# A change to a kernel

A Trainium2 kernel in raw Bass. Each change is traced through the code before it is run; then its result is given, and at the end why.

## The inputs

From the reference program:

~~~python
kernel_name = 'mk_flamingo_gated_d2_seqx_r2_5f9576'
~~~

The reference program's inputs, by name, type and shape:

~~~text
x: float32 [8, 100, 512]
ctx_1024: float32 [8, 722, 512]
mask_BxS2_ik0: int32 [8, 722]
g_xattn: float32 [2]
g_ffn: float32 [2]
L0_xattn_Wq: float32 [512, 512]
L0_xattn_bq: float32 [512]
L0_xattn_Wk: float32 [512, 512]
L0_xattn_bk: float32 [512]
L0_xattn_Wv: float32 [512, 512]
L0_xattn_bv: float32 [512]
L0_ffn_w1_w: float32 [2048, 512]
L0_ffn_w1_s: float32 [2048]
L0_ffn_w2_w: float32 [2048, 512]
L0_ffn_w2_s: float32 [2048]
L0_ffn_h1_w: float32 [2048, 2048]
L0_ffn_h1_s: float32 [2048]
L0_ffn_h2_w: float32 [2048, 2048]
L0_ffn_h2_s: float32 [2048]
L0_ffn_w3_w: float32 [512, 2048]
L0_ffn_w3_s: float32 [512]
L1_xattn_Wq: float32 [512, 512]
L1_xattn_bq: float32 [512]
L1_xattn_Wk: float32 [512, 512]
L1_xattn_bk: float32 [512]
L1_xattn_Wv: float32 [512, 512]
L1_xattn_bv: float32 [512]
L1_xattn_Wo: float32 [512, 512]
L1_xattn_bo: float32 [512]
L1_ffn_w_gate: float32 [2048, 512]
L1_ffn_w_up: float32 [2048, 512]
L1_ffn_w_down: float32 [512, 2048]
~~~

## The kernel

This version passes the check below. Parts that the changes do not touch are left out, as marked.

~~~python
from contextlib import ExitStack
import concourse.bass as bass
from concourse import mybir
F32 = mybir.dt.float32
F32R = mybir.dt.float32r
BF16 = mybir.dt.bfloat16
I32 = mybir.dt.int32
ALU = mybir.AluOpType
ACT = mybir.ActivationFunctionType
AX = mybir.AxisListType
MAXR = bass.bass_isa.ReduceOp.max
ADDR = bass.bass_isa.ReduceOp.add
B, S, D, T, H, W = 8, 100, 512, 722, 16, 32
N = B * S
HN = N // 2
KT = 6
KM = [128] * 5 + [T - 640]
SCALE = 1.0 / (32.0 ** 0.5)
# ... lines 19 to 23 left out
def raw32(ap):
    return ap.bitcast(F32)
# ... lines 26 to 28 left out
    def wait_ge(self, sem, value):
        if self.met.get(id(sem), 0) < value:
            self.eng.wait_ge(sem, value)
            self.met[id(sem)] = value
# ... lines 33 to 41 left out
HALF = [(0, 384), (384, T - 384)]
# ... lines 43 to 54 left out
def scaled_at(i):
    return i // 8 - 1 if i % 8 == 4 and i > 8 and i < NP else None
KEPT = 6
def out_at(i):
    return i // 8 - 1 if i in (14, 22, 30, 38, 46, 54, 61) else None
def turned_at(i):
# ... lines 61 to 72 stand in the diff
OUT_AT = {58 + i: i for i in range(TILES - 1)}
ROOTS = ((0, 1), (1, 3), (3, 6), (6, 7))
SCALED = ((0, 1), (1, 3), (3, 4), (4, 5), (5, 6), (6, 7))
def group_of(groups, n):
    return [n < n1 for _, n1 in groups].index(True)
JOBS, RINGS = list(FIRST), [list(FIRST), list(FIRST)]
# ... lines 79 to 148 left out
def flamingo_kernel(nc, t, out):
    top = ExitStack()
    with top:
# ... lines 152 to 167 left out
        X = [nc.dram_tensor(f"xs{i}", (B, S, D), F32, kind="Internal").ap() for i in range(2)]
        kd = nc.dram_tensor("kd", (4, 2, 128, T), F32, kind="Internal").ap()
        mrow = nc.dram_tensor("mrow", (B, 2, T), F32, kind="Internal").ap()
# ... lines 171 to 180 left out
        d_w = [sem(f"d_w{i}") for i in range(6)]
        d_x = sem("d_x")
        d_kd = [[sem(f"d_kd{h}{z}") for z in range(4)] for h in range(2)]
# ... lines 184 to 190 left out
        p_xt, p_job, p_q, p_sc, p_t, p_pv, p_res, p_xf, p_u, p_out, p_gu, p_tp, p_dn = (
            sem("p_" + n) for n in ("xt", "job", "q", "sc", "t", "pv", "res", "xf", "u", "out",
                                    "gu", "tp", "dn"))
        p_inv, p_low = sem("p_inv"), sem("p_low")
        a_g, a_wh, a_cx, a_xt, a_q, a_qh, a_job, a_exp, a_t, a_pv, a_fin = (
            sem("a_" + n) for n in ("g", "wh", "cx", "xt", "q", "qh", "job", "exp", "t", "pv", "fin"))
# ... lines 197 to 199 left out
        v_self, v_magic, v_sx, v_xn, v_wl, v_bq, v_xt, v_job, v_max, v_t, v_inv, v_sc, v_fin, v_cx = (
            sem("v_" + n) for n in ("self", "magic", "sx", "xn", "wl", "bq", "xt", "job", "max",
                                    "t", "inv", "sc", "fin", "cx"))
        v_x0, v_bias, v_low, v_xf, v_ul, v_part, v_clip, v_glu, v_hid, v_res, v_prj, v_st, v_id, v_scx, v_h, v_sch, v_hc, v_hq, v_out = (
            sem("v_" + n) for n in ("x0", "bias", "low", "xf", "ul", "part", "clip", "glu", "hid", "res", "prj", "st", "id",
                                    "scx", "h", "sch", "hc", "hq", "out"))
        g_ones, g_cx, g_ql, g_rx, g_low, g_tot = (sem("g_" + n) for n in ("ones", "cx", "ql", "rx", "low", "tot"))
        g_xf, g_ul, g_wh, g_mask, g_wl, g_rt, g_res = (
# ... lines 208 to 211 left out
        def at(name, place, shape, dt=F32):
            return nc.alloc_sbuf_tensor_at(name, shape, dt, offset=base + place)
# ... lines 214 to 216 left out
        PLACE = [dict(cx=0, wv=51200, P=42304, rx=99584, rr=101632, rs=101696, nmax=101824, wk=126976, V0=102400, V1=67584,
                      QS=178016, PT=23104, sum=97984, KS=154912, raw=143360, QT=190816, Qs=203616, kst=92160),
                 dict(cx=0, wv=23104, P=39488, rx=48160, rr=50208, rs=50272, nmax=50400, wk=51200, V0=92160, V1=67584,
                      QS=116736, PT=129536, sum=148736, KS=151552, raw=174656, QT=186208, Qs=199008, kst=202208)]
        for L in range(2):
            m, o = Room(), PLACE[L]
            rooms.append(m)
            m.cx = [at(f"cx{c}_{L}", o["cx"] + 11552 * i, [128, 4, T], F32R) for i, c in enumerate("hl")]
            m.wv = [at(f"wv{c}_{L}", o["wv"] + 8192 * i, [128, 4, D], F32R) for i, c in enumerate("hl")]
            m.P = at(f"P_{L}", o["P"], [128, 3, T])
            m.rx = at(f"rx_{L}", o["rx"], [128, H, W])
            m.rr = at(f"rr_{L}", o["rr"], [128, H])
            m.rs = at(f"rs_{L}", o["rs"], [128, 2 * H])
# ... lines 230 to 235 stand in the diff
            m.KS = at(f"KS_{L}", o["KS"], [98, 2, 4, T], F32R)
            m.raw = at(f"raw_{L}", o["raw"], [128, 4, T])
            m.QT = at(f"QT_{L}", o["QT"], [128, 4, N])
            m.Qs = [at(f"q{c}_{L}", o["Qs"] + 1600 * i, [128, 4, S], F32R) for i, c in enumerate("hl")]
            m.kst = [at(f"ks{c}_{L}", o["kst"] + 2912 * i, [128, T], F32R) for i, c in enumerate("hl")]
# ... lines 241 to 251 stand in the diff
        x0 = at("x0", 206912, [128, D])[0:S, :]
        act = [at(f"a{c}_f0", 51200 * i, [128, 16, N], F32R) for i, c in enumerate("hl")]
        wh = at("wh_f0", 102400, [128, 4, 1024], F32R)
        wl = at("wl_f0", 118784, [128, 4, 1024], F32R)
        raw = at("raw_f0", 135168, [128, 4, 1024])
        res = at("res_f0", 151552, [128, 16, N])
# ... lines 258 to 260 left out
        xf = [res_f[0:S, D * i:D * i + D] for i in range(B)]
        s3 = res_f[0:S, 8 * D:9 * D]
        tmp = at("tmp", 92160, [128, B, D])
# ... lines 264 to 269 left out
        wo = [at(f"wo{c}", 51200 + 8192 * i, [128, 4, D], F32R) for i, c in enumerate("hl")]
        xr = at("xr", 92160, [128, TILES, D])
        wos = at("wos", 174656, [128, 4, D])
        bo = at("bo1", 183296, [128, D])
        hs = at("hs", 151552, [128, 3, D])
        xq = at("xq", 157696, [128, 3, D], BF16)
        sg1 = at("sg1", 163104, [128, 3, D])
# ... lines 277 to 292 left out
        def kd_done(L, m):
            return 32 * (8 * L + m // 4 + 1)
# ... lines 295 to 304 left out
        def wait_ctx(w, L, b, half, k):
            if b == 0:
                w.wait_ge(v_cx, 8 * L + 4 * half + k + 1)
            else:
                w.wait_ge(g_cx, 56 * L + 8 * (b - 1) + 4 * half + k + 1)
        def wait_low_w(w, L, i):
# ... lines 311 to 317 stand in the diff
        def pair_of(i):
            return i // 8, i % 8 // 2, i % 2
        def scores_of(n):
            flat = ps[0:S, 0:3, :].rearrange("p a n -> p (a n)")
            off = (3 * 512 - T) * (n % 2)
            return flat[:, off:off + T]
# ... lines 324 to 333 left out
        def _(e):
            w = Waits(e)
            def attention(L):
                m = rooms[L]
                for k in range(4):
                    load_ctx(L, m, 0, 0, k)
                    load_w(L, m, k)
                for k in range(4):
                    load_ctx(L, m, 0, 1, k)
                if L == 0:
                    for b in range(4):
# ... lines 345 to 371 stand in the diff
                        load_w(L, m, i)
                    store_k(L, m, *K00[1:])
                    store_x(0)
                    store_k(L, m, *K01[1:])
                    store_x(1)
                    store_k(L, m, *K10[1:])
                    store_x(2)
                    store_k(L, m, *K11[1:])
                    store_x(3)
# ... lines 381 to 390 stand in the diff
                    for b in range(B):
                        w.wait_ge(d_xo[b], 32)
                    load_k(L, m, 0, 0)
                    spread_q(L, m, 0)
                    load_k(L, m, 0, 1)
                for k in range(4):
                    load_ctx(L, m, 1, 1, k)
                for i in range(NP):
                    b, p = divmod(i, 8)
                    if p in (0, 2):
                        load_k(L, m, b, 2 + p // 2)
# ... lines 402 to 405 left out
                    if p == 6 and b + 1 < B:
                        load_k(L, m, b + 1, 1)
                    if p == 3 and b + 1 < B:
                        spread_q(L, m, b + 1)
                    for j in beside(i):
                        if j[0] == "k":
                            store_k(L, m, *j[1:])
                    if p == 4 and b + 1 < B:
                        load_k(L, m, b + 1, 0)
# ... lines 415 to 437 left out
                    if p in (1, 5) and b + 2 < B:
                        for k in range(4):
                            load_ctx(L, m, b + 2, p // 4, k)
# ... lines 441 to 447 left out
            def fetch(item):
                r = FETCHED[item]
                if r >= 4:
                    w.wait_ge(a_raw, FREE_AT[FETCH[r - 4]] + 1)
                ap = weight(item[1]) if item[0] == "unit" else block_of(item[1])
                e.dma_start(raw[:, r % 4, :], ap).then_inc(d_raw[r % 4], 16)
# ... lines 454 to 460 stand in the diff
                b = ADDED[n]
                w.wait_ge(g_res, n + 1)
                e.dma_start(X[1][b], xf[b]).then_inc(d_xo[b], 16)
            def load_ctx(L, m, b, half, k):
                off, n = HALF[half]
                if b:
                    wait_ctx(w, L, b - 1, half, k)
                e.dma_start(m.raw[:, k, off:off + n], t["ctx"][b, k][:, off:off + n]).then_inc(d_ctx[half][k], 16)
            def store_k(L, m, b, g, half):
                n = 4 * b + g
                off, size = HALF[half]
                w.wait_ge(v_job, NJOB * L + JOB["k", b, g, half] + 1)
                if n >= 4:
# ... lines 474 to 480 stand in the diff
                if n >= 2:
                    w.wait_ge(p_sc, LAST * L + 4 * (n - 2) + 4)
                if L == 0:
                    e.dma_start(raw32(m.KS[96:98, z, :, :]),
                                mrow[b].unsqueeze(1).to_broadcast([2, 4, T])).then_inc(d_ks[z], 16)
                for half in range(2):
                    w.wait_ge(d_kd[half][n % 4], kd_done(L, n))
                for r, c in enumerate((0, 1, 0)):
                    e.dma_start(raw32(m.KS[32 * r:32 * r + 32, z, :, :]),
                                kd[n % 4, c].rearrange("(j p) n -> p j n", j=4)).then_inc(d_ks[z], 16)
            def spread_q(L, m, b):
# ... lines 492 to 497 left out
                for r, c in enumerate((0, 0, 1)):
                    for j in range(4):
                        to = m.QS[32 * r:32 * r + 32, z, :, :].rearrange("p (g j) q -> p g j q", j=4)[:, :, j, :]
                        e.dma_start(raw32(to), raw32(m.Qs[c][32 * j:32 * j + 32, :, :])).then_inc(d_qs[z], 16)
# ... lines 502 to 534 left out
        def _(e):
# ... lines 536 to 544 left out
            def attention(L):
                m = rooms[L]
                R = 98 if L == 0 else 96
                def job(j):
                    bank = ring_bank(L, j)
                    ring_free(j)
                    o = job_out(m, j, bank)
# ... lines 552 to 558 stand in the diff
                                ins = e.matmul(o, m.wk[x][:, k, 128 * j[2]:128 * j[2] + 128], m.cx[y][:, k, off:off + n],
                                               start=(k == 0 and c == 0), stop=(k == 3 and c == 2))
                            else:
                                kt = j[2]
                                ins = e.matmul(o, m.cx[y][:, k, 128 * kt:128 * kt + KM[kt]], m.wv[x][:, k, :],
                                               start=(k == 0 and c == 0), stop=(k == 3 and c == 2))
                    ins.then_inc(p_job, 1)
# ... lines 566 to 584 left out
                def scores(i):
# ... lines 586 to 596 left out
                    e.matmul(ps[0:S, 1, 0:T - 512], q[0], k[0][:, 512:T], start=True, stop=True)
                    e.matmul(ps[0:S, 1, 1024 - T:512], q[1], k[1][:, 0:T - 512], start=True, stop=True).then_inc(p_sc, 1)
                    e.matmul(ps[0:S, 2, :], q[1], k[1][:, T - 512:T], start=True, stop=True).then_inc(p_sc, 1)
                def turn(i):
                    w.wait_ge(a_exp, LAST * L + 2 * i + 2)
                    w.wait_ge(a_q, 8 * L + 8)
                    for x, bank in enumerate((3, 4, 6)):
                        if i:
                            w.wait_ge(v_t, 3 * (NP * L + i - 1) + x + 1)
                        for kt in (2 * x, 2 * x + 1):
                            for h in range(2):
                                o = 200 * (kt % 2) + S * h
                                ins = e.transpose(ps[0:KM[kt], bank, o:o + S],
                                                  m.P[0:S, (2 * i + h) % 3, 128 * kt:128 * kt + KM[kt]], ident[0:S, 0:S])
                        ins.then_inc(p_t, 1)
                def weigh(i):
                    b, g, pr = pair_of(i)
                    w.wait_ge(v_t, 3 * (NP * L + i) + 3)
                    w.wait_ge(v_job, NJOB * L + JOB["v", b, KT - 1] + 1)
                    ring_free(("pv", i))
                    o = ps[:, ring_bank(L, ("pv", i)), 0:4 * S]
                    for kt in range(KT):
                        r = KM[kt]
                        ins = e.matmul(o, m.V[b % 2][0:r, kt, g, 128 * pr:128 * pr + 128], m.PT[0:r, i % 2, :, kt, :],
                                       start=(kt == 0), stop=(kt == KT - 1))
# ... lines 622 to 651 left out
                    ins.then_inc(p_xf, 1)
                def turn_x(b):
                    if b >= 4:
                        w.wait_ge(p_q, 8 * L + 4)
                    turn_in((8 if L == 0 else 24) - 7 + b, b, m.xtile[b], v_xt, 8 * L, v_xn, p_xt)
                def query(half, groups=range(4)):
# ... lines 658 to 664 stand in the diff
                        elif L:
                            w.wait_ge(v_res, B)
                        i = 0
                        for k in range(4):
                            for x, y in PAIRS:
                                ins = e.matmul(ps[:, bank, 0:400], m.wq[x][:, k, 128 * g:128 * g + 128], m.xT[y][:, k, :],
                                               start=(i == 0), stop=(i == 11))
                                i += 1
                        ins.then_inc(p_q, 1)
                if L:
                    w.wait_ge(v_res, 1)
# ... lines 676 to 693 stand in the diff
                query(1, range(3))
                scores(0)
                query(1, [3])
                job(V4)
                def project(n):
                    z, r = n % 2, ROWS[n]
# ... lines 700 to 708 left out
                for i in range(NP):
# ... lines 710 to 718 left out
                    for j in beside(i):
                        job(j)
# ... lines 721 to 860 left out
            def inputs(u, n0, n1, last, ready, count):
# ... lines 862 to 872 left out
                if last:
                    ins.then_inc(p_u, 1)
            attention(0)
            for u in range(2, 16):
                w.wait_ge(v_glu, 2 * u - 2)
                products(u, [(k, [(ps[:, 4 * (u % 2) + 2 * x + half, 0:HN], (128 * (4 * x + k), 128 * (4 * x + k) + 128),
                                   (k, HN * half, HN * half + HN), False, k == 0, k == 3)
                                  for x in range(2) for half in range(2)]) for k in range(4)]).then_inc(p_u, 1)
            for u in range(16, 80):
# ... lines 882 to 889 left out
                products(u, [(8 * q + kk, [(ps[:, p + half, 0:HN], (128 * kk, 128 * kk + 128),
                                            (8 * q + kk, HN * half, HN * half + HN), False,
                                            q == 0 and i == 0, q == 1 and i == 7) for half in range(2)])
                             for i, kk in enumerate(order)]).then_inc(p_u, 1)
            w.wait_ge(a_gelu, 62)
            for u in range(80, 88):
                products(u, [(2 * (u - 80) + kk, [(ps[0:S, b, :], (512 * kk, 512 * kk + 512),
                                                   (2 * (u - 80) + kk, S * b, S * b + S), True,
                                                   u == 80 and kk == 0, u == 87 and kk == 1) for b in range(B)])
                             for kk in range(2)]).then_inc(p_u, 1)
            attention(1)
        @block.vector
        def _(e):
# ... lines 903 to 905 left out
            e.memset(magic[:, 1:2], -MAGIC).then_inc(v_magic, 1)
            e.memset(magic[:, 2:3], 1.0).then_inc(v_magic, 1)
            def turned(i, hi_sem, count, hi, lo, done):
                bank = ps[:, i % 2, 0:400].rearrange("p (k q) -> p k q", k=4)
                w.wait_ge(hi_sem, count)
# ... lines 911 to 917 stand in the diff
                    e.tensor_tensor(wlow[i // 4][1][:, k, :], m.stage[i % 6], raw32(wlow[i // 4][0][:, k, :]),
                                    ALU.subtract).then_inc(v_wl, 1)
                def low_ctx(half, k):
                    off, size = HALF[half]
                    w.wait_ge(a_cx, 64 * L + 4 * half + k + 1)
                    e.tensor_tensor(m.cx[1][:, k, off:off + size], m.raw[:, k, off:off + size],
                                    raw32(m.cx[0][:, k, off:off + size]), ALU.subtract).then_inc(v_cx, 1)
                def low_job(j):
                    o = job_out(m, j, ring_bank(L, j))
                    w.wait_ge(a_job, NJOB * L + JOB[j] + 1)
# ... lines 928 to 934 stand in the diff
                        e.tensor_tensor(low, o.rearrange("p (g r n) -> p g r n", g=4, r=2), raw32(high_columns(m, j)),
                                        ALU.subtract).then_inc(v_job, 1)
                def peak(n):
                    w.wait_ge(p_sc, LAST * L + n + 1)
                    if n >= 4:
# ... lines 940 to 942 left out
                def low_turned(i):
                    for x, bank in enumerate((3, 4, 6)):
                        hi, lo = (m.PT[:, i % 2, c, 2 * x:2 * x + 2, :] for c in range(2))
                        w.wait_ge(a_t, 3 * (NP * L + i) + x + 1)
                        e.tensor_tensor(lo, ps[:, bank, 0:400].rearrange("p (k n) -> p k n", k=2), raw32(hi),
                                        ALU.subtract).then_inc(v_t, 1)
                def low_weighed(i):
                    b, g, pr = pair_of(i)
                    hi = slice(64 * pr, 64 * pr + 64)
                    w.wait_ge(a_pv, NP * L + i + 1)
                    w.wait_ge(g_ql, 8 * L + b + 1)
                    me.then(e.tensor_tensor(m.sum[hi, :], ps[hi, ring_bank(L, ("pv", i)), 2 * S:4 * S], m.sum[hi, :], ALU.add))
                    me.settle()
                    for h in range(2):
                        to, lo = 64 * pr + 32 * h, 64 * (1 - pr) + 32 * h
                        e.tensor_tensor(m.QT[to:to + 32, g, S * b:S * b + S],
                                        ps[lo:lo + 32, ring_bank(L, ("pv", i)), S * h:S * h + S],
# ... lines 960 to 1033 left out
                def low_normal(b):
                    x = slice(S * b, S * b + S)
                    w.wait_ge(a_xf, b - KEPT + 1)
                    e.tensor_tensor(act[1][:, 0:4, x], ps[:, ring_bank(L, ("xn", b)), 0:400].rearrange("p (k q) -> p k q", k=4),
                                    raw32(act[0][:, 0:4, x]), ALU.subtract).then_inc(v_xf, 1)
# ... lines 1039 to 1044 left out
                def stats_x(b):
                    if L == 0:
                        w.wait_ge(d_xl[b], 16)
                    else:
                        w.wait_ge(g_res, ADDED.index(b) + 1)
# ... lines 1050 to 1058 left out
                for k in range(4):
                    split_w(k)
                    low_ctx(0, k)
                for k in range(4):
                    low_ctx(1, k)
                if L == 0:
                    w.wait_ge(d_const, 48)
                    for l in range(2):
# ... lines 1067 to 1080 stand in the diff
                    split_w(9)
# ... lines 1082 to 1092 stand in the diff
                    me.then(e.tensor_scalar(s3, s3, G["f0"][0:S], None, ALU.mult))
                    me.settle()
                    w.wait_ge(p_u, UNITS)
                    for n in range(5):
                        scaled_out(n)
                    low_job(K00)
                    scaled_out(5)
                    scaled_out(6)
                    low_job(K01)
                    scaled_out(7)
                    stats_x(0)
                    stats_x(1)
                    low_job(K10)
                    stats_x(2)
# ... lines 1107 to 1129 stand in the diff
                peak(0)
                peak(1)
                low_job(V4)
                for i in range(NP + 1):
                    early = scaled_at(i) is not None or L == 0 and i < 58 and (
                        out_at(i) is not None or turned_at(i) is not None)
# ... lines 1136 to 1152 left out
                    for j in beside(i):
                        low_job(j)
# ... lines 1155 to 1260 left out
            def low_unit(u):
                z, r = u % 4, FETCHED["unit", u] % 4
                w.wait_ge(g_wh, u - 2)
                if u >= 4:
                    w.wait_ge(p_u, u - 3)
                    w.wait_ge(a_raw, FREE_AT["unit", u - 4] + 1)
                e.tensor_tensor(wl[:, z, :], raw[:, r, :], raw32(wh[:, z, :]), ALU.subtract).then_inc(v_ul, 1)
            for u in range(UNITS):
# ... lines 1269 to 1276 left out
                for k in hidden_after(u):
# ... lines 1278 to 1280 left out
                    e.tensor_tensor(act[1][:, k, :], res[:, k, :], raw32(act[0][:, k, :]),
# ... lines 1282 to 1284 left out
                if u == 40:
# ... lines 1286 to 1289 left out
                    me.then(e.tensor_scalar(tot[:, 0:3], tot[:, 12:15], 1.0 / (INNER * D), 1e-5, ALU.mult, ALU.max))
# ... lines 1291 to 1303 left out
        def _(e):
            w = Waits(e)
            e.dma_start(m32, t["mask"]).then_inc(d_mask, 16)
            e.dma_start(cols[:, 0:t["cols"].shape[1]], t["cols"]).then_inc(d_const, 16)
            e.dma_start(gt[:, :], t["g"].partition_broadcast(128)).then_inc(d_const, 16)
            e.dma_start(ident[:, :], t["ident"]).then_inc(d_const, 16)
            def turned(i, p_sem, count, hi, done):
                bank = ps[:, i % 2, 0:400].rearrange("p (k q) -> p k q", k=4)
                w.wait_ge(p_sem, count)
# ... lines 1313 to 1319 stand in the diff
                def high_ctx(b, half, ks=range(4)):
                    off, n = HALF[half]
                    for k in ks:
                        w.wait_ge(d_ctx[half][k], 16 * (8 * L + b + 1))
                        if b:
                            w.wait_ge(p_job, NJOB * L + LAST_OF[b - 1, half] + 1)
                        e.activation(m.cx[0][:, k, off:off + n], m.raw[:, k, off:off + n], ACT.Copy).then_inc(a_cx, 1)
                def high_job(j):
                    o = job_out(m, j, ring_bank(L, j))
                    w.wait_ge(p_job, NJOB * L + JOB[j] + 1)
# ... lines 1330 to 1338 stand in the diff
                            w.wait_ge(p_pv, NP * L + 8 * (j[1] - 2) + 8)
# ... lines 1340 to 1346 stand in the diff
                    if b:
                        w.wait_ge(d_qs[(b - 1) % 2], qs_done(L, b - 1))
                    w.wait_ge(a_q, 8 * L + (4 if b < 4 else 8))
                    e.activation(m.Qs[0][:, :, :], m.QT[:, :, S * b:S * b + S], ACT.Copy).then_inc(a_qh, 1)
                def weights(n):
                    i, c, r = n // 2, n % 4, n % (2 * H)
# ... lines 1353 to 1357 left out
                        w.wait_ge(v_inv, B * L + n // H - 1)
                    e.activation(m.P[0:S, n % 3, :], scores_of(n), ACT.Exp, bias=m.nmax[0:S, c:c + 1],
                                 accum_out=m.rs[0:S, r:r + 1]).then_inc(a_exp, 1)
                def high_turned(i):
                    for x, bank in enumerate((3, 4, 6)):
                        w.wait_ge(p_t, 3 * (NP * L + i) + x + 1)
# ... lines 1364 to 1369 stand in the diff
                    b, g, pr = pair_of(i)
                    hi = slice(64 * pr, 64 * pr + 64)
                    w.wait_ge(p_pv, NP * L + i + 1)
                    if i:
                        w.wait_ge(v_fin, LAST * L + 2 * i)
                    e.activation(m.sum[hi, :], ps[hi, ring_bank(L, ("pv", i)), 0:2 * S], ACT.Copy).then_inc(a_pv, 1)
                def add_bias(b):
                    w.wait_ge(v_sc, B * L + b + 1)
                    for g in range(4):
                        x = m.QT[:, g, S * b:S * b + S]
                        e.activation(x, x, ACT.Identity, bias=bcol(f"bv{L}", g)).then_inc(a_fin, 1)
# ... lines 1381 to 1384 left out
                def high_out(n):
# ... lines 1386 to 1389 left out
                    for h in range(2):
                        w.wait_ge(d_kd[h][3], kd_done(L, 4 * B - 1))
# ... lines 1392 to 1404 left out
                                 ACT.Copy).then_inc(a_xf, 1)
                def turned_x(b):
                    if b >= 4:
                        w.wait_ge(p_q, 8 * L + 4)
                    turned(b, p_xt, 8 * L + b + 1, m.xT[0][:, :, S * (b % 4):S * (b % 4) + S], a_xt)
                def high_query(half, groups=range(4)):
# ... lines 1411 to 1417 stand in the diff
                                     bias=bcol(f"bq{L}", g), scale=SCALE).then_inc(a_q, 1)
                if L:
                    w.wait_ge(p_u, 84)
                for k in range(4):
                    high_ctx(0, 0, [k])
                    split_w(k)
                high_ctx(0, 1)
                if L:
                    w.wait_ge(p_u, 86)
# ... lines 1427 to 1460 stand in the diff
                    e.activation(gt[:, :], gt[:, :], ACT.Tanh).then_inc(a_g, 1)
# ... lines 1462 to 1468 stand in the diff
                high_query(1, range(3))
                weights(0)
                weights(1)
                high_query(1, [3])
                high_job(V4)
                for i in range(NP + 1):
# ... lines 1475 to 1487 left out
                    for j in beside(i)[:1]:
                        high_job(j)
# ... lines 1490 to 1497 left out
                    for j in beside(i)[1:]:
                        high_job(j)
# ... lines 1500 to 1537 left out
                def round_h(n, part=slice(0, INNER)):
                    r = ROWS[n]
                    w.wait_ge(v_sch, n + 1)
                    e.activation(hb[n % 3][0:r, part], hb[n % 3][0:r, part], ACT.Identity, scale=ax[0:r, 7, n:n + 1],
                                 bias=magic[0:r, 0:1]).then_inc(a_rh, 1)
                def cast_h(n):
# ... lines 1544 to 1548 left out
                    e.activation(hq[0:r, n % 2, :], hb[n % 3][0:r, :], ACT.Identity, bias=magic[0:r, 1:2]).then_inc(a_hq, 1)
# ... lines 1550 to 1580 left out
            def measure_low(u):
# ... lines 1582 to 1590 left out
                e.activation(raw[:, r, :], raw32(wl[:, z, :]), ACT.Abs, accum_out=low[:, z, 0:1]).then_inc(a_raw, 1)
            attention(0)
            for u in range(UNITS):
                if u + 3 < UNITS and u not in LATE:
                    measure_low(u + 3)
                if u < 16:
                    for half in range(2):
                        w.wait_ge(p_u, u + 1)
# ... lines 1599 to 1602 left out
                elif u < 80 and u % 2:
                    layer, n = (u - 16) // 32, (u - 16) % 32 // 2
                    p = 2 * (n % 4)
                    w.wait_ge(p_u, u + 1)
# ... lines 1607 to 1610 left out
                for k in hidden_after(u):
# ... lines 1612 to 1615 left out
                    if u >= 15:
                        w.wait_ge(p_u, u + 1)
# ... lines 1618 to 1625 left out
                if u in QUANT_AT:
# ... lines 1627 to 1633 left out
                    e.activation(qst[i % 2], raw[:, r, :], ACT.Identity, bias=magic[:, 1:2]).then_inc(a_raw, 1)
            attention(1)
        @block.gpsimd
        def _(e):
            w = Waits(e)
            me = Chain(w, g_self)
            e.memset(raw32(rooms[0].QS[96:98, :, :, :]), 1.0).then_inc(g_ones, 1)
            w.wait_ge(g_ones, 1)
            e.memset(nh[:, :], -0.5).then_inc(g_nh, 1)
            def attention(L):
                m = rooms[L]
                def low_ctx(b, half, ks=range(4)):
                    off, n = HALF[half]
                    for k in ks:
                        w.wait_ge(g_ones, 1)
                        w.wait_ge(a_cx, 64 * L + 8 * b + 4 * half + k + 1)
                        e.tensor_tensor(m.cx[1][:, k, off:off + n], m.raw[:, k, off:off + n],
                                        raw32(m.cx[0][:, k, off:off + n]), ALU.subtract).then_inc(g_cx, 1)
                def low_q(b):
                    w.wait_ge(a_qh, 8 * L + b + 1)
                    e.tensor_tensor(m.Qs[1][:, :, :], m.QT[:, :, S * b:S * b + S], raw32(m.Qs[0][:, :, :]),
# ... lines 1655 to 1659 left out
                def low_wo(k):
                    w.wait_ge(a_wo, k + 1)
                    e.tensor_tensor(wo[1][:, k, :], wos[:, k, :], raw32(wo[0][:, k, :]), ALU.subtract).then_inc(g_wo, 1)
                def low_out(n):
                    r = ROWS[n]
                    w.wait_ge(a_oh, n + 1)
                    e.tensor_tensor(oT[n % 2][1][:, :, 0:r], m.QT[:, :, ROW0[n]:ROW0[n] + r], raw32(oT[n % 2][0][:, :, 0:r]),
# ... lines 1667 to 1690 left out
                def low_wq(i):
                    w.wait_ge(a_wh, 12 * L + i + 1)
                    e.tensor_tensor(m.wq[1][:, i % 4, :], m.stage[i % 6], raw32(m.wq[0][:, i % 4, :]),
                                    ALU.subtract).then_inc(g_wl, 1)
                def add_residual(n):
                    b = ADDED[n]
                    w.wait_ge(v_res, RESIDUALS.index(b) + 1)
                    w.wait_ge(d_xl[b], 32)
                    e.tensor_tensor(xf[b], xf[b], tmp[0:S, b, :], ALU.add).then_inc(g_res, 1)
# ... lines 1700 to 1723 left out
                def split_kept(b):
# ... lines 1725 to 1729 left out
                    e.tensor_tensor(act[1][:, 0:4, x], m.QT[:, :, x], raw32(act[0][:, 0:4, x]), ALU.subtract).then_inc(g_xf, 1)
                def prepare(u):
# ... lines 1732 to 1735 left out
                    e.tensor_tensor(wl[:, z, :], raw[:, r, :], raw32(wh[:, z, :]), ALU.subtract).then_inc(g_ul, 1)
# ... lines 1737 to 1742 left out
                def quantize(n):
# ... lines 1744 to 1746 left out
                    me.then(e.tensor_scalar(h, h, ax[0:r, 1, n:n + 1], MAGIC, ALU.mult, ALU.add))
                    me.settle()
                    me.then(e.tensor_scalar(h, h, MAGIC - 128.0, MAGIC + 127.0, ALU.max, ALU.min))
                    me.settle()
                    if n >= 3:
# ... lines 1752 to 1757 stand in the diff
                    me.then(e.tensor_scalar(mf, mf, -1.0, 10000.0, ALU.add, ALU.mult))
                    me.settle()
                    e.tensor_copy(m.KS[0:B, 0, 0, :], mf).then_inc(g_mask, 1)
# ... lines 1761 to 1776 stand in the diff
                low_ctx(1, 0)
                for i in range(NP):
                    b, p = divmod(i, 8)
                    if scaled_at(i + 1) is not None:
                        spread_sums(scaled_at(i + 1))
# ... lines 1782 to 1831 left out
            def spread_low(u):
                w.wait_ge(a_raw, FREE_AT["unit", u] + 1)
                if u >= 4:
                    w.wait_ge(p_u, u - 3)
                e.partition_all_reduce(low[:, u % 4, 1:2], low[:, u % 4, 0:1], 128, MAXR).then_inc(g_low, 1)
            def high_unit(u):
                z, r = u % 4, FETCHED["unit", u] % 4
                w.wait_ge(d_raw[r], raw_done(("unit", u)))
                if u >= 4:
                    w.wait_ge(p_u, u - 3)
# ... lines 1842 to 1853 left out
def kernel(**inputs):
# ... lines 1855 to 1857 left out
    I = {k: np.asarray(v) for k, v in inputs.items()}
    def w512(w):
        return w.T.reshape(4, 128, 512).transpose(1, 0, 2)
    def col(v):
        return v.reshape(-1, 128).T
    a = {
        "x": I["x"],
        "ctx": I["ctx_1024"].transpose(0, 2, 1).reshape(B, 4, 128, T),
# ... lines 1866 to 1875 left out
    for L in range(2):
# ... lines 1877 to 1883 left out
    a["w3"] = I["L0_ffn_w3_w"].T.reshape(8, 2, 128, 512).transpose(0, 2, 1, 3).reshape(8, 128, 1024)
    gu = [I[n].reshape(4, 512, 4, 128).transpose(0, 3, 2, 1).reshape(4, 128, 2048) for n in ("L1_ffn_w_gate", "L1_ffn_w_up")]
    dn = I["L1_ffn_w_down"].T.reshape(4, 4, 128, 512).transpose(0, 2, 1, 3).reshape(4, 128, 2048)
# ... lines 1887 to 1893 left out
    out = nc.dram_tensor("out", (B, S, D), F32, kind="ExternalOutput").ap()
# ... lines 1895 to 1897 left out
~~~

## The check

Each version is built for the chip and then run in the instruction-level simulator with its race detector on. The run must end, and the outputs must be finite and agree with the reference within bounds. A version can fail by a data race, a semaphore race, a deadlock, NaN or inf, wrong values, a read of memory that it has not written, or a refusal by the build. The simulator fills memory that was never written with NaN and refuses most reads of bytes that still belong to an earlier tile.

## Change 1, to the kernel above

~~~diff
--- before.py
+++ after.py
@@ -61,12 +61,12 @@
     if i == NP - 1:
         return KEPT
     return i // 8 - 2 if i % 8 == 1 and 16 < i < NP else None
-FIRST = ([("k", 0, g, half) for g in range(3) for half in range(2)] + [("k", 0, 3, 0)] +
-         [("v", 0, kt) for kt in range(KT - 1)])
-K00, K01, K10, K11, K20, K21, K30, V0, V1, V2, V3, V4 = FIRST
+FIRST = ([("k", 0, g, half) for g in range(3) for half in range(2)] + [("v", 0, kt) for kt in range(3)] +
+         [("k", 0, 3, 0)] + [("v", 0, kt) for kt in range(3, KT - 1)])
+K00, K01, K10, K11, K20, K21, V0, V1, V2, K30, V3, V4 = FIRST
 RESIDUALS = (5, 7, 0, 1, 2, 3, 4, 6)
-ADDED = (0, 1, 2, 3, 5, 7, 4, 6)
-BY_POOL = (6, 7)
+ADDED = (0, 1, 2, 3, 4, 5, 7, 6)
+BY_POOL = (10, 11)
 TILES = 7
 ROW0 = [115 * i for i in range(TILES)]
 ROWS = [115] * 6 + [N - 690]
@@ -230,6 +230,7 @@
             m.nmax = at(f"nmax_{L}", o["nmax"], [128, 4])
             m.wk = [at(f"wk{c}_{L}", o["wk"] + 8192 * i, [128, 4, D], F32R) for i, c in enumerate("hl")]
             V = [at(f"V{z}_{L}", o[f"V{z}"], [128, KT * 2 * D], F32R) for z in range(2)]
+            tail = at(f"xt_{L}", o["V1"] + 16384, [128, 4, D])
             m.QS = at(f"QS_{L}", o["QS"], [98, 2, H, S], F32R)
             PT = at(f"PT_{L}", o["PT"], [128, 2 * 2 * KT * 2 * S], F32R)
             m.sum = at(f"sum_{L}", o["sum"], [128, 2 * S])
@@ -241,11 +242,11 @@
             m.V = [v[:, :].rearrange("p (k g n) -> p k g n", k=KT, g=4) for v in V]
             m.PT = PT[:, :].rearrange("p (z k c n) -> p z c k n", z=2, k=KT, c=2)
             m.wq = [V[1][:, 2048 * c:2048 * c + 2048].rearrange("p (k n) -> p k n", k=4) for c in (0, 1)]
+            m.kst0 = [[y[:, z + 722 * c:z + 722 * c + T] for c in (0, 1)] for y, z in ((PT, 3200), (V[0], 4096))]
             m.xT = [PT[:, 1600 * c:1600 * c + 1600].rearrange("p (k n) -> p k n", k=4) for c in (0, 1)]
             QTf = m.QT[:, :, :].rearrange("p g n -> p (g n)")
             m.stage = [QTf[:, 512 * i:512 * i + 512] for i in range(6)]
             m.xtile = [m.P[0:S, :, :].rearrange("p a n -> p (a n)")[:, D * i:D * i + D] for i in range(4)]
-            tail = at(f"xt_{L}", o["V1"] + 16384, [128, 4, D])
             m.xtile += [tail[0:S, i, :] for i in range(4)]
         mf = at("mf", PLACE[0]["KS"] + 16 * T, [B, T])[:, :]
         m32 = mf.bitcast(I32)
@@ -311,7 +312,9 @@
             if i in BY_POOL:
                 w.wait_ge(g_wl, 2 * L + BY_POOL.index(i) + 1)
             else:
-                w.wait_ge(v_wl, 10 * L + i + 1 - (2 if i > BY_POOL[-1] else 0))
+                w.wait_ge(v_wl, 10 * L + i + 1)
+        def kst_of(m, b, g):
+            return m.kst if b or g in (0, 3) else m.kst0[g - 1]
         def high_columns(m, j):
             v = m.V[j[1] % 2][0:KM[j[2]], j[2], :, :]
             return v.rearrange("p g (r n) -> p g r n", r=4)[:, :, 0:4:3, :]
@@ -345,27 +348,28 @@
                         load_x(m, b)
                     for i in range(4, 8):
                         load_w(L, m, i)
-                    for b in range(4, 8):
+                    store_k(L, m, *K00[1:])
+                    store_k(L, m, *K01[1:])
+                    for b in (4, 5):
                         load_x(m, b)
-                    load_w(L, m, 8)
-                    load_w(L, m, 9)
-                    store_k(L, m, *K00[1:])
+                    store_k(L, m, *K10[1:])
+                    for b in (6, 7):
+                        load_x(m, b)
                     for c in range(2):
                         w.wait_ge(g_mask, c + 1)
                         e.dma_start(mrow[:, c, :], raw32(m.KS[0:B, 0, c, :])).then_inc(d_mrow, 16)
-                    store_k(L, m, *K01[1:])
-                    load_w(L, m, 10)
-                    load_w(L, m, 11)
-                    store_k(L, m, *K10[1:])
-                    for k in range(4):
-                        load_ctx(L, m, 1, 0, k)
                     store_k(L, m, *K11[1:])
+                    for i in range(8, 12):
+                        load_w(L, m, i)
+                    store_k(L, m, *K20[1:])
+                    store_k(L, m, *K21[1:])
                     w.wait_ge(d_mrow, 32)
                     load_k(L, m, 0, 0)
-                    store_k(L, m, *K20[1:])
-                    store_k(L, m, *K21[1:])
+                    for k in range(3):
+                        load_ctx(L, m, 1, 0, k)
+                    load_k(L, m, 0, 1)
                     store_k(L, m, *K30[1:])
-                    load_k(L, m, 0, 1)
+                    load_ctx(L, m, 1, 0, 3)
                     spread_q(L, m, 0)
                 else:
                     for i in range(4, 12):
@@ -381,10 +385,9 @@
                     store_k(L, m, *K20[1:])
                     store_x(4)
                     store_k(L, m, *K21[1:])
-                    store_x(5)
+                    for n in range(5, 8):
+                        store_x(n)
                     store_k(L, m, *K30[1:])
-                    for n in (6, 7):
-                        store_x(n)
                     for k in range(4):
                         load_ctx(L, m, 1, 0, k)
                     w.wait_ge(v_xn, 24)
@@ -454,7 +457,7 @@
             def load_w(L, m, i):
                 if i >= 6:
                     wait_low_w(w, L, i - 6)
-                e.dma_start(m.stage[i % 6], t[f"{('wk', 'wq', 'wv')[i // 4]}{L}"][:, i % 4, :]).then_inc(d_w[i % 6], 16)
+                e.dma_start(m.stage[i % 6], t[f"{('wk', 'wv', 'wq')[i // 4]}{L}"][:, i % 4, :]).then_inc(d_w[i % 6], 16)
             def load_x(m, b):
                 e.dma_start(m.xtile[b], t["x"][b]).then_inc(d_xl[b], 16)
             def store_x(n):
@@ -474,7 +477,7 @@
                     w.wait_ge(d_ks[n % 2], ks_done(L, n - 4))
                 for c in range(2):
                     e.dma_start(kd[n % 4, c][:, off:off + size],
-                                raw32(m.kst[c][:, off:off + size])).then_inc(d_kd[half][n % 4], 16)
+                                raw32(kst_of(m, b, g)[c][:, off:off + size])).then_inc(d_kd[half][n % 4], 16)
             def load_k(L, m, b, g):
                 n = 4 * b + g
                 z = n % 2
@@ -552,7 +555,7 @@
                     half = half_of(j)
                     for k in range(4):
                         wait_ctx(w, L, j[1], half, k)
-                        wait_low_w(w, L, (0 if j[0] == "k" else 8) + k)
+                        wait_low_w(w, L, (0 if j[0] == "k" else 4) + k)
                         for c, (x, y) in enumerate(PAIRS):
                             if j[0] == "k":
                                 off, n = HALF[half]
@@ -658,7 +661,7 @@
                     for g in groups:
                         bank = (2, 3, 4, 6)[g]
                         w.wait_ge(v_xt, 8 * L + 4 * half + 4)
-                        for k in range(4, 8):
+                        for k in range(8, 12):
                             wait_low_w(w, L, k)
                         if half:
                             w.wait_ge(a_q, 8 * L + g + 1)
@@ -676,18 +679,18 @@
                 job(K00)
                 if L:
                     w.wait_ge(v_res, 2)
-                for j in (K01, K10, K11, K20, K21, K30):
+                for j in (K01, K10, K11, K20, K21, V0):
                     job(j)
                 turn_x(0)
                 turn_x(1)
-                job(V0)
+                job(V1)
                 turn_x(2)
                 turn_x(3)
-                job(V1)
+                job(V2)
                 query(0)
                 turn_x(4)
                 turn_x(5)
-                job(V2)
+                job(K30)
                 turn_x(6)
                 turn_x(7)
                 job(V3)
@@ -911,7 +914,7 @@
                 e.tensor_tensor(lo, bank, raw32(hi), ALU.subtract).then_inc(done, 1)
             def attention(L):
                 m = rooms[L]
-                wlow = {0: m.wk, 1: m.wq, 2: m.wv}
+                wlow = {0: m.wk, 1: m.wv, 2: m.wq}
                 def split_w(i):
                     k = i % 4
                     w.wait_ge(a_wh, 12 * L + i + 1)
@@ -928,7 +931,8 @@
                     if j[0] == "k":
                         off, n = HALF[j[3]]
                         bias = bcol(f"bk{L}", j[2])
-                        e.scalar_tensor_tensor(m.kst[1][:, off:off + n], o, bias, raw32(m.kst[0][:, off:off + n]),
+                        hi, lo = kst_of(m, j[1], j[2])
+                        e.scalar_tensor_tensor(lo[:, off:off + n], o, bias, raw32(hi[:, off:off + n]),
                                                ALU.add, ALU.subtract).then_inc(v_job, 1)
                     else:
                         low = m.V[j[1] % 2][0:KM[j[2]], j[2], :, 64:192].rearrange("p g (r n) -> p g r n", r=2)
@@ -1067,14 +1071,14 @@
                         i = 4 * COL[f"bq{l}"]
                         e.tensor_scalar(cols[:, i:i + 4], cols[:, i:i + 4], SCALE, None, ALU.mult).then_inc(v_bq, 1)
                     low_job(K00)
+                    for i in range(4, 8):
+                        split_w(i)
                     low_job(K01)
                     stats_x(0)
                     stats_x(1)
                     low_job(K10)
                     stats_x(2)
                     stats_x(3)
-                    split_w(4)
-                    split_w(5)
                     low_job(K11)
                     low_job(K20)
                     split_w(8)
@@ -1082,11 +1086,8 @@
                     low_job(K21)
                     for b in range(4):
                         normal_x(b)
-                    low_job(K30)
-                    split_w(10)
-                    split_w(11)
                 else:
-                    for i in (4, 5, 8, 9, 10, 11):
+                    for i in range(4, 10):
                         split_w(i)
                     w.wait_ge(d_s3, 16)
                     w.wait_ge(a_g, 1)
@@ -1107,23 +1108,23 @@
                     stats_x(3)
                     low_job(K11)
                     low_job(K20)
+                    low_job(K21)
                     for b in range(4):
                         normal_x(b)
-                    low_job(K21)
-                    low_job(K30)
+                low_job(V0)
                 turned_x(0)
                 turned_x(1)
-                low_job(V0)
+                low_job(V1)
                 turned_x(2)
                 turned_x(3)
-                low_job(V1)
                 for b in range(4, 8):
                     stats_x(b)
+                low_job(V2)
                 for b in range(4, 8):
                     normal_x(b)
                 turned_x(4)
                 turned_x(5)
-                low_job(V2)
+                low_job(K30)
                 turned_x(6)
                 turned_x(7)
                 low_job(V3)
@@ -1313,7 +1314,7 @@
                 e.activation(hi, bank, ACT.Copy).then_inc(done, 1)
             def attention(L):
                 m = rooms[L]
-                whigh = {0: m.wk, 1: m.wq, 2: m.wv}
+                whigh = {0: m.wk, 1: m.wv, 2: m.wq}
                 def split_w(i):
                     w.wait_ge(d_w[i % 6], 16 * (2 * L + i // 6 + 1))
                     e.activation(whigh[i // 4][0][:, i % 4, :], m.stage[i % 6], ACT.Copy).then_inc(a_wh, 1)
@@ -1330,9 +1331,10 @@
                     if j[0] == "k":
                         off, n = HALF[j[3]]
                         i = 4 * j[1] + j[2]
-                        if i:
-                            w.wait_ge(d_kd[j[3]][(i - 1) % 4], kd_done(L, i - 1))
-                        e.activation(m.kst[0][:, off:off + n], o, ACT.Identity,
+                        if i >= 3:
+                            last = 0 if i == 3 else i - 1
+                            w.wait_ge(d_kd[j[3]][last % 4], kd_done(L, last))
+                        e.activation(kst_of(m, j[1], j[2])[0][:, off:off + n], o, ACT.Identity,
                                      bias=bcol(f"bk{L}", j[2])).then_inc(a_job, 1)
                     else:
                         if j[1] >= 2:
@@ -1340,7 +1342,10 @@
                         if j[1] == 1:
                             w.wait_ge(p_q, 8 * L + 8)
                         if L and j[1] == 0:
-                            w.wait_ge(g_res, B)
+                            w.wait_ge(g_res, (2, 4, 7, 8)[min(j[2], 3)])
+                        if j[1] == 0 and j[2] >= 4:
+                            for h in range(2):
+                                w.wait_ge(d_kd[h][2], kd_done(L, 2))
                         e.activation(high_columns(m, j), o.rearrange("p (g r n) -> p g r n", g=4, r=2),
                                      ACT.Copy).then_inc(a_job, 1)
                 def high_q(b):
@@ -1364,6 +1369,9 @@
                         w.wait_ge(p_q, 8 * L + 8)
                         if i >= 2:
                             w.wait_ge(p_pv, NP * L + i - 1)
+                        if i == 1:
+                            for h in range(2):
+                                w.wait_ge(d_kd[h][1], kd_done(L, 1))
                         e.activation(m.PT[:, i % 2, 0, 2 * x:2 * x + 2, :],
                                      ps[:, bank, 0:400].rearrange("p (k n) -> p k n", k=2), ACT.Copy).then_inc(a_t, 1)
                 def high_weighed(i):
@@ -1411,7 +1419,7 @@
                     for g in groups:
                         bank = (2, 3, 4, 6)[g]
                         w.wait_ge(p_q, 8 * L + 4 * half + g + 1)
-                        for i in (7, 11):
+                        for i in (9, 11):
                             wait_low_w(w, L, i)
                         w.wait_ge(v_bq, L + 1)
                         e.activation(m.QT[:, g, HN * half:HN * half + HN], ps[:, bank, 0:400], ACT.Identity,
@@ -1427,34 +1435,28 @@
                 if L == 0:
                     w.wait_ge(d_const, 48)
                     high_job(K00)
-                    high_job(K01)
-                    split_w(4)
-                    split_w(5)
-                    high_job(K10)
-                    split_w(6)
-                    split_w(7)
-                    high_job(K11)
-                    high_job(K20)
-                    split_w(8)
-                    split_w(9)
+                    for i in range(4, 8):
+                        split_w(i)
+                    for j in (K01, K10, K11, K20):
+                        high_job(j)
+                    for i in range(8, 12):
+                        split_w(i)
                     high_job(K21)
-                    high_job(K30)
-                    split_w(10)
-                    split_w(11)
                 else:
                     for i in range(4, 8):
                         split_w(i)
                     w.wait_ge(p_u, 87)
                     for i in range(8, 12):
                         split_w(i)
-                    for j in (K00, K01, K10, K11, K20, K21, K30):
+                    for j in (K00, K01, K10, K11, K20, K21):
                         high_job(j)
+                high_job(V0)
                 turned_x(0)
                 turned_x(1)
-                high_job(V0)
+                high_job(V1)
                 turned_x(2)
                 turned_x(3)
-                high_job(V1)
+                high_job(V2)
                 high_query(0)
                 high_q(0)
                 if L == 0:
@@ -1462,7 +1464,7 @@
                 e.activation(warm[:, :], ident[:, 0:1], ACT.Exp)
                 turned_x(4)
                 turned_x(5)
-                high_job(V2)
+                high_job(K30)
                 turned_x(6)
                 turned_x(7)
                 high_job(V3)
@@ -1752,6 +1754,7 @@
                         w.wait_ge(p_tp, TURN["x", n - 3] + 1)
                     e.tensor_scalar(xq[0:r, n % 3, :], h, -MAGIC, None, ALU.add).then_inc(g_xq, 1)
                 if L == 0:
+                    w.wait_ge(v_cx, 8)
                     w.wait_ge(d_mask, 16)
                     me.then(e.tensor_copy(mf, m32))
                     me.settle()
@@ -1761,16 +1764,16 @@
                     w.wait_ge(g_mask, 1)
                     e.tensor_tensor(m.KS[0:B, 0, 1, :], mf, raw32(m.KS[0:B, 0, 0, :]), ALU.subtract).then_inc(g_mask, 1)
                     input_roots(0)
-                    low_wq(6)
-                    low_wq(7)
+                    low_wq(10)
+                    low_wq(11)
                     input_roots(1)
                 else:
-                    low_wq(6)
-                    low_wq(7)
-                    for n in range(4):
+                    low_wq(10)
+                    low_wq(11)
+                    for n in range(6):
                         add_residual(n)
                     input_roots(0)
-                    for n in range(4, 8):
+                    for n in range(6, 8):
                         add_residual(n)
                     input_roots(1)
                 low_q(0)
~~~

### Trace

1. The hunks, in order.
- FIRST: K30 moves behind V2. ADDED is reordered and BY_POOL becomes (10, 11).
- `tail` is allocated earlier. New `m.kst0` aliases PT columns 3200..4644 (g=1) and V[0] columns 4096..5540 (g=2).
- `wait_low_w` drops its offset. `kst_of` is new.
- Sync queue: loads, `store_k` and `store_x` are reordered. The weight order becomes wk, wv, wq. `store_k` reads `kst_of`.
- PE: v jobs wait on weights 4..7, `query` waits on 8..11, and the job order follows FIRST.
- Vector: `wlow` is reordered, `low_job` writes `kst_of`, and `split_w` covers 0..9.
- Scalar: `whigh` is reordered. `high_job`, `high_turned` and `high_query` get new `d_kd`, `g_res` and weight waits.
- GpSimd: a new `v_cx` wait, `low_wq(10)`, `low_wq(11)`, and residuals split 6+2.

2. Semaphore counts. Vector runs `split_w` for 0..9 in order in both layers, so `10 * L + i + 1` is exact. Pool runs 10 and 11, giving `g_wl` 1 and 2 at L=0. Scalar splits 0..11 in order, matching `12 * L + i + 1`. Jobs on PE, Scalar and Vector all follow K00..K21, V0, V1, V2, K30, V3, V4, as `JOB` numbers them.

3. Is there a deadlock at L=0? The sync queue blocks in this order:
- `load_w(6)` and `load_w(7)` need `v_wl` 1 and 2.
- `store_k(K00)` and `store_k(K01)` follow. Scalar reaches K01 after `split_w(4..7)`, whose loads are already issued.
- `g_mask` needs `v_cx` 8, which is met in Vector's opening.
- `load_w(8..11)` need splits 2..5.
- `store_k(K21)`: Scalar splits 8..11 first, and those loads precede it on the queue.
- `load_k(0,1)` needs `d_kd[h][1]`, already stored.
- `store_k(K30)` needs PE's `query(0)`, which needs `g_wl` 2. Pool's `input_roots(0)` precedes `low_wq(10)` and needs `stats_x(0..3)`, which come before `low_job(K11)`.
- `load_ctx(1,0,3)` and `spread_q` come last, and K30 depends on neither.
No cycle appears in the printed lines.

4. Reuse of `m.stage`, which aliases QT. Load i overwrites slot i%6 after `wait_low_w(i - 6)`. `high_query` overwrites QT after waiting on 9 and 11. These give `v_wl` 10 and `g_wl` 2, which count the completed reads of all twelve splits. This check closes.

5. `kst0[0]` in PT. The layout is (z k c n) with n=200, so z=0 spans 0..2400 and z=1 spans 2400..4800. `xT` covers 0..3200, which is disjoint from 3200..4644. The first overwrite is `high_turned(1)`, which now waits `d_kd[h][1]` at `kd_done(0,1)`=32 for both halves. `low_turned(1)` follows through `a_t`. Later odd trips stand behind that wait on Scalar's queue.

6. `kst0[1]` in V[0]. Each kt spans 1024 columns, so 4096..5540 touches kt 4 and kt 5. `j[2] >= 4` waits `d_kd[h][2]` at 32 before V4 and ("v",0,5), and the low write follows `a_job`. K30 reuses `m.kst` after `d_kd[0][0]` (`last = 0`). For i=4 the wait is `d_kd[half][3]`, which is the previous user. The removed waits for i=1 and i=2 guarded `m.kst`, which those jobs no longer write. At L=0 all of this is ordered.

7. The same aliases at L=1, where offsets differ.
- PT sits at 129536, so `kst0[0]` covers 129536+12800=142336 to 148112. That range lies inside `raw` (135168..151552) of the feed-forward stage.
- K10's high write follows `w.wait_ge(p_u, 87)` on Scalar. Loads into `raw` finish before their units are consumed. The last Pool and Vector reads of `raw` feed unit 87, and the lines of `products` are left out.
- PE runs K00 after all units, so `p_job` implies unit 87 was issued before it. The Trainium skill, TensorE page, states that matmuls complete in program order. Those matmuls stand behind PE's waits for `g_wh` and `g_low`, so the reads of `raw` are done.

8. V0 at L=1 is at 92160, the same address as `tmp` (8 slots of 2048 bytes, 92160..108544).
- `kst0[1]` starts at 92160+16384=108544, just past `tmp`, and ends at 114320, inside `wh` (102400..118784). K20 follows all unit matmuls, so this closes as in step 7.
- V's kt occupies 4096 bytes, so kt0 covers tmp slots 0 and 1, kt1 covers 2 and 3, kt2 covers 4 and 5, and kt3 covers 6 and 7.
- With ADDED=(0,1,2,3,4,5,7,6), `g_res` 2 and 4 cover the first two. kt2 needs 6 and waits 7. kt3 needs 8 and waits 8.
- kt4 and kt5 lie beyond `tmp`.
Every wait is sufficient.

9. Does the 7 or the new residual order close a cycle at L=1?
- Pool adds n=0..5 (b 0..5) and then runs `input_roots(0)`. Adding b=4 needs `v_res` ≥ 7, and b=6 needs 8.
- Vector's `scaled_out(0..7)` all finish before `stats_x(0)` and wait on no printed Pool count. Their body is left out.
- `input_roots(0)` needs stats 0..3, which need `g_res` 4, met already. `normal_x(0..3)` then proceeds after `low_job(K21)`.
- `high_job(V2)` needs `g_res` 7, which comes after `input_roots(0)` and before any stats 4..7.
- `add_residual` needs `d_xl[b]` 32, and those loads are left out.
- On sync, `store_x(5..7)` now precede `store_k(K30)`. They need only `g_res` 8, which is independent of K30.
No cycle appears here.

10. The swap of wv and wq at L=1. wv (23104..39488) is now written by splits 4..7, which come after `p_u` 86 rather than 87. It aliases `act[0]`, whose chunks are 3200 bytes each. Bytes 23104..39488 span chunks 7..12. Unit u reads chunks 2(u−80) and 2(u−80)+1, so chunk 12 is read by u=86.
- The increments follow the pattern `w.wait_ge(p_u, u + 1)` for unit u, so `p_u` 86 covers units through 85, which is chunks up to 11.
- Chunk 12 spans 38400..41600.
- wv hi is 23104..31296 (chunks 7..9), and it is safe under 86.
- wv lo is 31296..39488. Its k=3 slice is 37440..39488, which overlaps chunk 12 in 38400..39488.

11. Who writes wv lo k=3? Vector's `split_w(7)`, which waits only `a_wh` ≥ 20. Scalar's `split_w(7)` increments that after `p_u` 86 and before `w.wait_ge(p_u, 87)`. Vector's own `w.wait_ge(p_u, UNITS)` comes after the split loop.
- The old code confirms the count. wq at 67584..83968 lies in `act[1]` (51200+), offsets 16384..32768, chunks 5..10, read by u ≤ 85, which needs 86. The old wv reached chunk 12, needing 87, and stood behind the 87 wait.
- The `d_w[1]` load for i=7 waits only on `v_wl` 12.
- The stage slots at 186208 alias `res`, which gives no printed link to unit 86.
- Vector's unit loop ends with `low_unit(87)`, which waits `p_u` 84.
So Vector's write of `act[0]` chunk 12 bytes is unordered against unit 86's matmul reads.

12. Weighing. Steps 2 to 9 close. Step 11 leaves a write-after-read between Vector's `split_w(7)` at L=1 and PE's unit 86, with the matching 87 wait now guarding wq instead of wv. The ordering is absent on every schedule, so the race detector should report it in the second attention layer. The tail of Vector's unit loop is left out and is the remaining uncertainty. The forecast is a data race.

Verdict before the run: it fails with a data race (chance of passing: 12 in 100).

### Result

The version failed with a data race.

~~~text
RaceCondition: Single-core race (core 0)
WRITE(wvl_1_76) without proper synchronization with prior op READ(ah_f0_99) which is PE instruction #5762, but this WRITE is only synchronized with PE instructions through #5761.
Prior Instruction I-10382 :  PE Matmult wait:S[v_hid]>=45 out=[dt.float32@ps_set:[[4096, 100], [1, 512]]] in=[dt.float32r@wh_f0_101_set+2048:[[4096, 128], [1, 512]], dt.float32r@ah_f0_99_set+9600:[[12800, 128], [1, 100]]] start_tensor_calc=False stop_tensor_calc=False tile_size=(128, 128) tile_position=(0, 0) 
Current Instruction I-16877 : DVE TensorTensor wait:S[a_wh]>=20 out=[dt.float32r@wvl_1_76_set+1536:[[2048, 128], [1, 512]]] in=[dt.float32@QT_1_92_set+512:[[3200, 128], [1, 512]], dt.float32@wvh_1_75_set+1536:[[2048, 128], [1, 512]]] op=AluOpType.subtract  update:S[v_wl]++1
~~~

## Trying a fix

Steps 10 and 11 found this fault: `wvl_1` is wv lo, +1536 its k=3 slice, and `ah_f0`+9600 is chunk 12. PE #5762 is unit 86's first read; `a_wh` 20 carries only `p_u` 86. Scalar's split 7 needs 87, upstream of Vector's.

~~~diff
--- before.py
+++ after.py
@@ -1444,8 +1444,8 @@
                     high_job(K21)
                 else:
-                    for i in range(4, 8):
+                    for i in range(4, 7):
                         split_w(i)
                     w.wait_ge(p_u, 87)
-                    for i in range(8, 12):
+                    for i in range(7, 12):
                         split_w(i)
                     for j in (K00, K01, K10, K11, K20, K21):
~~~

Vector's split 7 now inherits 87 through `a_wh` 20, so unit 86's reads of chunk 12 are finished. Slices k=0 to 2 of wv lo end at byte 37440, inside chunk 11, which 86 covers. No count changes, and Scalar already made this wait with only splits before it, so a new deadlock is unlikely. A later layer 1 fault in left-out lines, hidden by this stop, is the main risk. Chance of passing: 82 in 100.

The patched version passed the check.

The run confirms that the patched version passes; it was not run on a chip. The patch cures the fault and keeps the whole change. "Scalar's split 7 needs 87" is loose: its own write, wv hi k=3, ends at byte 31296 in chunk 9, which 86 covers. That write gives up a possible overlap with unit 86. The same wait on Vector before its `split_w(7)` would also mend it.

## Why change 1 failed

The deciding rule is the message's: a write must be ordered by semaphores after an earlier read of the same bytes on another engine. Before the change, `wv` was split by i=8..11, behind Scalar's wait for 87, and Vector inherited that order through `a_wh`.

A chip is exposed too (not run): the Trainium skill, Trainium Architecture, states that engines run in parallel and synchronize only through semaphores, so a late unit 86 would read weight residues as activations.

The trace in hindsight. Steps 10 and 11 decided it. One clause of step 9 is false as an ordering: `g_res` 7 need not come before stats 4..7, since `stats_x(4)` and `stats_x(5)` wait only for `g_res` 5 and 6. This did not affect the verdict.

The doubt of step 12 about the left-out tail of Vector's unit loop is settled: the message shows that no stronger PE wait stands there.

Several steps rested on left-out lines: step 11's "loop ends with `low_unit(87)`", step 7's use of `products`, and the bodies of `input_roots` and `scaled_out` in steps 3 and 9. The patched version keeps the `kst0` aliases and the residual order, and the check raised nothing on them. The trace named no second fault.

To carry over. When a change swaps the order in which buffers at fixed SBUF offsets are filled, convert each buffer's byte range into the last unit that still reads the aliased tensor. Then check that every writer of the buffer, of the low part as well as of the high part, is still ordered after the last unit that reads the bytes it writes, by its own wait or through the semaphore of an engine that waited.
